# A change to a kernel

A Trainium2 kernel in Tile for eight cores. Each change is traced through the code before it is run; then its result is given, and at the end why.

## The inputs

From the reference program:

~~~python
kernel_name = 'mk_hybrid_d1_jaxref_r8_21788d'
~~~

The reference program's inputs, by name, type and shape, before any split over the cores:

~~~text
L0_attn_a_x: bfloat16 [2, 1024, 256]
L0_attn_a_wq: bfloat16 [256, 256]
L0_attn_a_wk: bfloat16 [256, 64]
L0_attn_a_wv: bfloat16 [256, 64]
L0_attn_a_wo: bfloat16 [256, 256]
L0_attn_b_Wq: bfloat16 [256, 256]
L0_attn_b_bq: bfloat16 [256]
L0_attn_b_Wk: bfloat16 [256, 256]
L0_attn_b_bk: bfloat16 [256]
L0_attn_b_Wv: bfloat16 [256, 256]
L0_attn_b_bv: bfloat16 [256]
L0_attn_b_Wo: bfloat16 [256, 256]
L0_attn_b_bo: bfloat16 [256]
L0_ffn_w_gate_up: bfloat16 [2048, 256]
L0_ffn_w_down: bfloat16 [256, 1024]
~~~

## The kernel

This version passes the check below.

~~~python
from itertools import chain
import ml_dtypes
import numpy as np
import concourse.bass as bass
import concourse.tile as tile
from concourse import mybir
BF = mybir.dt.bfloat16
F32 = mybir.dt.float32
F16 = mybir.dt.float16
ACTF = mybir.ActivationFunctionType
ALU = mybir.AluOpType
AX = mybir.AxisListType
NEG = -1.0e30
PARTS = ((0, 128), (128, 256))
SPLIT = 4
BANKS = (((0, 1, 2, 3),), ((0, 1, 2, 3), (4, 5, 6, 7)))
def pieces(part, bank):
    lo, hi = PARTS[part]
    out, off = [], 0
    for j in BANKS[part][bank]:
        q0 = max(lo, 32 * j)
        out.append((j, off, q0 - lo, hi - q0))
        off += hi - q0
    return out, off
def _f16(a):
    return np.ascontiguousarray(a).astype(np.float16)
def _tables():
    freq = 10000.0 ** (-(np.arange(4) * (2.0 / 8)))
    row = np.arange(128) % 32
    d, quad = row // 4, row % 4
    sign = np.where(d % 2 == 0, -1.0, 1.0)
    def tab(pos, is_b):
        ph = pos[None, :] * freq[d // 2][:, None]
        return np.where(is_b[:, None], sign[:, None] * np.sin(ph), np.cos(ph))
    tk = tab(np.arange(1024).astype(np.float64), quad % 2 == 1)
    percore = np.zeros((4, 128, 256))
    mask = np.zeros((4, 128, 288))
    kap = np.arange(128)
    tau = np.arange(128) % 32
    kb = 4 * (kap % 32) + kap // 32
    for i in range(4):
        percore[i] = tab(4.0 * np.arange(256) + i, quad >= 2)
        mask[i, :, 0:128] = np.where(kap[None] <= 4 * tau[:, None] + i, 0, NEG)
        mask[i, :, 128:256] = np.where(kb[None] <= 4 * tau[:, None] + i, 0, NEG)
        mask[i, :, 256:288] = tau[:, None] == np.arange(32)[None]
    return _f16(tk), _f16(percore), mask.astype(ml_dtypes.bfloat16)
class Side:
    def __init__(self, gen):
        self.gen, self.over = gen, False
    def step(self):
        if not self.over:
            self.over = next(self.gen, self) is self
    def drain(self):
        while not self.over:
            self.step()
def input_shard_spec():
    return {"L0_attn_a_x": ("core_a", None, None)}
def kernel(tc, ins, outs):
    _Kernel(tc, ins, outs).run()
class _Kernel:
    def __init__(self, tc, ins, outs):
        self.tc, self.nc, self.ins, self.out = tc, tc.nc, ins, outs[0]
    def run(self):
        tc, nc = self.tc, self.nc
        with (
            tc.sbuf_pool(name="const", bufs=1) as cp,
            tc.sbuf_pool(name="work", bufs=2) as wp,
            tc.psum_pool(name="ps", bufs=1) as pp,
            tc.tile_pool(name="dram", bufs=1, space=bass.MemoryType.DRAM) as dp,
            nc.allow_non_contiguous_dma(reason="small bias loads"),
        ):
            self.cp, self.wp, self.pp, self.dp = cp, wp, pp, dp
            self.loads()
            self.acc = pp.tile([128, 2, 256], F32, name="acc", tag="acc", bufs=1)
            nc.vector.memset(self.acc[:], 0.0)
            self.nacc = 0
            self.pend = []
            self.done = 0
            with tc.manual_schedule(engines={mybir.EngineType.PE, mybir.EngineType.DVE, mybir.EngineType.Activation, mybir.EngineType.Pool}):
                self.body()
    def drive(self, main, side):
        for _ in main:
            side.step()
    def body(self):
        side = Side(chain(self.project_a(), self.early(8, self.take("OTa"), self.wox, self.take("x_own"), "a")))
        side.step()
        self.drive(self.attention_a(0), side)
        self.drive(self.attention_a(1), side)
        side.drain()
        self.side = None
        self.done = 0
        self.tail_a()
        self.drive(self.attention_b(0), self.side)
        self.drive(self.attention_b(1), self.side)
        self.side.drain()
        self.tail_b()
    def take(self, name):
        return lambda: getattr(self, name)
    def loads(self):
        nc, cp, ins = self.nc, self.cp, self.ins
        tk_np, pc_np, mk_np = _tables()
        mk_d = nc.inline_tensor(mk_np, "masks")
        tk_d = nc.inline_tensor(tk_np, "rope_k")
        pc_d = nc.inline_tensor(pc_np, "percore")
        id_d = nc.inline_tensor(_f16(np.eye(128)), "ident")
        idb_d = nc.inline_tensor(np.eye(128).astype(ml_dtypes.bfloat16), "identb")
        self.pid = nc.partition_id()
        self.i = i = self.pid % 4
        self.b = self.pid // 4
        x = ins["L0_attn_a_x"]
        self.x_all = cp.tile([128, 8, 256], BF, name="x_all")
        xv = x[0].rearrange("(j p) d -> p j d", p=128)
        self.w3 = cp.tile([128, 2, 384], BF, name="w3")
        self.xT = cp.tile([128, 2, 1024], BF, name="xT")
        self.tk = cp.tile([128, 1024], F16, name="tk")
        self.pc = cp.tile([128, 256], F16, name="pc")
        self.mk = cp.tile([128, 288], BF, name="mk")
        self.ident = cp.tile([128, 128], F16, name="ident")
        S = SPLIT
        nc.sync.dma_start(out=self.x_all[:, 0:S], in_=xv[:, 0:S])
        for k, (n, a, b) in enumerate((("wk", 256, 320), ("wq", 0, 256), ("wv", 320, 384))):
            nc.scalar.dma_start(out=self.w3[:, :, a:b], in_=ins["L0_attn_a_" + n].rearrange("(c p) n -> p c n", p=128))
        nc.sync.dma_start_transpose(out=self.xT[:, :, 0 : 128 * S], in_=x[0, 0 : 128 * S])
        self.identb = cp.tile([128, 128], BF, name="identb")
        nc.scalar.dma_start(out=self.identb[:], in_=idb_d[:])
        nc.scalar.dma_start(out=self.tk[:], in_=tk_d[:])
        nc.sync.dma_start(out=self.x_all[:, S:8], in_=xv[:, S:8])
        nc.sync.dma_start_transpose(out=self.xT[:, :, 128 * S :], in_=x[0, 128 * S :])
        nc.sync.dma_start(out=self.ident[:], in_=id_d[:])
        nc.gpsimd.dma_start(
            out=self.pc[:], in_=pc_d[bass.ds(i, 1)].rearrange("o p f -> (o p) f")
        )
        nc.gpsimd.dma_start(
            out=self.mk[:], in_=mk_d[bass.ds(i, 1)].rearrange("o p f -> (o p) f")
        )
        self.ones = cp.tile([128, 128], BF, name="ones")
        nc.vector.memset(self.ones[:], 1.0 / 256)
        self.eps = cp.tile([128, 1], F32, name="eps")
        nc.vector.memset(self.eps[:], 1e-5)
        self.half = cp.tile([128, 8], F32, name="half")
        nc.vector.memset(self.half[:], -0.5)
        self.vauga = cp.tile([128, 8, 8, 32], BF, name="vauga")
        nc.vector.memset(self.vauga[:, :, :, 8:32], 1.0)
        warm = self.pp.tile([128, 128], F32, name="warm", tag="s", bufs=3)
        for _ in range(60):
            nc.tensor.matmul(warm[:], self.ones[:], self.ones[:], start=True, stop=True)
        zero = self.zero = cp.tile([128, 1024], BF, name="zero")
        nc.gpsimd.memset(zero[:], 0.0)
        self.on = [cp.tile([128, 16, 32], F16, name=f"on{k}") for k in range(2)]
        self.bqk = cp.tile([128, 2, 4], BF, name="bqk")
        self.bvc = cp.tile([128, 4], BF, name="bvc")
        self.wox = cp.tile([128, 8, 256], BF, name="wox")
        for t in (self.wox, *self.on, self.bqk, self.bvc):
            nc.gpsimd.memset(t[:], 0.0)
        self.KTb = [cp.tile([128, 2, 512], F16, name=f"KTb{a}") for a in range(2)]
        self.hB = [cp.tile([128, 2, 512], F16, name=f"hB{a}") for a in range(2)]
        self.OTb = cp.tile([128, 4, 256], F16, name="OTb")
        self.vaugb = cp.tile([128, 8, 16, 32], BF, name="vaugb")
        self.rs = cp.tile([128, 8], F32, name="rsx")
        wo = ins["L0_attn_a_wo"].rearrange("(L g s d) n -> L g d s n", L=2, g=4, s=4)
        for L in range(2):
            for g in range(4):
                nc.sync.dma_start(out=self.wox[32 * g : 32 * g + 8, 4 * L : 4 * L + 4], in_=wo[L, g])
        self.wgu = cp.tile([128, 2, 2048], BF, name="wgu")
        nc.sync.dma_start_transpose(out=self.wgu[:], in_=ins["L0_ffn_w_gate_up"][:])
        self.wd = cp.tile([128, 8, 256], BF, name="wd")
        nc.sync.dma_start_transpose(out=self.wd[:], in_=ins["L0_ffn_w_down"][:])
        self.wkb, self.wvb = (cp.tile([128, 2, 256], BF, name=n) for n in ("wkb", "wvb"))
        nc.sync.dma_start_transpose(out=self.wkb[:], in_=ins["L0_attn_b_Wk"][:])
        nc.sync.dma_start_transpose(out=self.wvb[:], in_=ins["L0_attn_b_Wv"][:])
        self.wqb = cp.tile([128, 2, 512], BF, name="wqb")
        pad = self.dp.tile([512, 256], BF, name="padWq")
        nc.sync.dma_start(out=pad[:].rearrange("(p c) f -> p (c f)", p=128), in_=zero[:, 0:1024])
        for c in range(2):
            for p in range(2):
                nc.sync.dma_start(
                    out=pad[:].rearrange("(t g q d) n -> t g q (d n)", t=4, g=4, q=2)[2 * c + p, :, p],
                    in_=ins["L0_attn_b_Wq"].rearrange("(c g p d) n -> c g p (d n)", c=2, g=4, p=2)[c, :, p],
                )
        nc.sync.dma_start_transpose(out=self.wqb[:], in_=pad[:])
        pad = self.dp.tile([256, 512], BF, name="padWo")
        nc.sync.dma_start(out=pad[:].rearrange("(p c) f -> p (c f)", p=128), in_=zero[:, 0:1024])
        for c in range(2):
            for p in range(2):
                nc.sync.dma_start(
                    out=pad[:].rearrange("n (t g r) -> n t g r", t=4, g=4)[:, 2 * c + p, :, 0:16],
                    in_=ins["L0_attn_b_Wo"].rearrange("n (c g p d) -> n c g p d", c=2, g=4, p=2)[:, c, :, p],
                )
        self.wob = cp.tile([128, 4, 256], BF, name="wob")
        nc.sync.dma_start_transpose(out=self.wob[:], in_=pad[:])
        nc.sync.dma_start(out=self.bqk[:, 1, 0:2], in_=ins["L0_attn_b_bk"].rearrange("(c r) -> r c", c=2))
        bq, bv = (
            ins["L0_attn_b_" + n].rearrange("(c g p d) -> g p d c", c=2, g=4, p=2) for n in ("bq", "bv")
        )
        for g in range(4):
            for p in range(2):
                r = 32 * g + 16 * p
                nc.sync.dma_start(
                    out=self.bqk[r : r + 16, 0].rearrange("d (c p) -> d c p", p=2)[:, :, p], in_=bq[g, p]
                )
                nc.sync.dma_start(
                    out=self.bvc[32 * g : 32 * g + 16].rearrange("d (c p) -> d c p", p=2)[:, :, p], in_=bv[g, p]
                )
        self.bo = cp.tile([128, 256], BF, name="bo")
        nc.sync.dma_start(out=self.bo[:], in_=ins["L0_attn_b_bo"][:].partition_broadcast(128))
    def ybank(self, shape, name):
        return self.pp.tile(shape, F32, name=name, tag="y", bufs=1)
    def slot(self, shape, dt=F32, name="s"):
        return self.pp.tile(shape, dt, name=name, tag="s", bufs=3)
    def heat(self, n):
        ps = self.slot([128, 512], F32, "heat")
        for _ in range(n):
            self.nc.tensor.matmul(ps[:], self.zero[:, 0:128], self.zero[:, 0:512], start=True, stop=True)
    def ln(self, src, tag, act=False):
        nc, wp = self.nc, self.wp
        st = wp.tile([128, 6], F32, name="st" + tag, bufs=1)
        mv = wp.tile([128, 2], F32, name="mv" + tag, bufs=1)
        rs = wp.tile([128, 2], F32, name="rs" + tag, bufs=1)
        h = wp.tile([128, 256], F16, name="h" + tag, bufs=1)
        nc.vector.bn_stats(st[:], src)
        nc.vector.bn_aggr(mv[:], st[:])
        nc.gpsimd.tensor_scalar(rs[:, 0:1], mv[:, 1:2], 1e-5, None, ALU.add)
        nc.gpsimd.tensor_tensor(rs[:, 0:1], rs[:, 0:1], self.half[:, 0:1], ALU.pow)
        if act:
            nc.gpsimd.tensor_scalar(rs[:, 1:2], mv[:, 0:1], rs[:, 0:1], -1.0, ALU.mult, ALU.mult)
        yield
        if act:
            nc.scalar.activation(h[:], src, ACTF.Identity, bias=rs[:, 1:2], scale=rs[:, 0:1])
        else:
            nc.vector.tensor_scalar(h[:], src, mv[:, 0:1], rs[:, 0:1], ALU.subtract, ALU.mult)
        return h
    def turn(self, dst, h):
        nc = self.nc
        ps = self.slot([128, 2, 128], F16, "tp")
        for c in range(2):
            nc.tensor.transpose(ps[:, c], h[:, 128 * c : 128 * c + 128], self.ident[:])
        nc.scalar.copy(dst[:], ps[:])
    def attend(self, part, T, hd, kt, qt, vaug, kv_of, ot, mask, scale):
        banks = BANKS[part]
        for t in range(T):
            half = self.nacc % 2
            self.nacc += 1
            for b in range(len(banks)):
                p = self.scores(part, t, b, kt, qt, mask, scale)
                self.pend.append((part, t, b, p, half, hd, vaug, kv_of, ot, b == len(banks) - 1))
                if len(self.pend) > 2:
                    self.pv(*self.pend.pop(0))
                yield
    def warm(self, n):
        for k in range(n):
            for g in range(4):
                nc = self.nc
                nc.tensor.matmul(
                    self.acc[32 * g : 32 * g + 32, k % 2, 160:256],
                    self.zero[:, 0:32],
                    self.zero[:, 0:96],
                    start=False,
                    stop=False,
                    skip_group_check=True,
                )
    def flush(self):
        while self.pend:
            self.pv(*self.pend.pop(0))
    def scores(self, part, t, b, kt, qt, mask, scale):
        nc, wp = self.nc, self.wp
        lo, hi = PARTS[part]
        pcs, W = pieces(part, b)
        ps = [self.slot([128, 2, 512]) for _ in range(2)]
        for j, off, q0, w in pcs:
            diag = 32 * j >= lo
            for g in range(4) if diag else ():
                nc.tensor.matmul(
                    ps[g // 2][:, g % 2, off : off + 32],
                    mask[32 * g : 32 * g + 32],
                    self.mk[32 * g : 32 * g + 32, 256:288],
                    start=True,
                    stop=False,
                    skip_group_check=True,
                )
            for g in range(4):
                nc.tensor.matmul(
                    ps[g // 2][:, g % 2, off : off + w],
                    kt(g, t, j),
                    qt[32 * g : 32 * g + 32, t, q0:],
                    start=not diag,
                    stop=True,
                    skip_group_check=True,
                )
        out = []
        for pair in range(2):
            p = wp.tile([128, 2, W], BF, name="p", tag=f"p{W}", bufs=8)
            nc.scalar.activation(p[:], ps[pair][:, :, 0:W], ACTF.Exp, scale=scale)
            out.append(p)
        return out
    def pv(self, part, t, b, p, half, hd, vaug, kv_of, ot, last):
        nc, wp = self.nc, self.wp
        lo, hi = PARTS[part]
        nq = hi - lo
        acc = self.acc[:, half]
        jl = hi // 32 - 1
        pcs, W = pieces(part, b)
        for j, off, q0, w in pcs:
            for g in range(4):
                nc.tensor.matmul(
                    acc[32 * g : 32 * g + 32, q0:nq],
                    vaug[:, j, kv_of(g, t)],
                    p[g // 2][:, g % 2, off : off + w],
                    start=(j == 0),
                    stop=(j == jl),
                    skip_group_check=True,
                )
        self.warm(1)
        if not last or t % 2 == 0:
            return
        nb = nq // 32
        tr = wp.tile([128, 2 * nb, 32], F32, name="tr", tag=f"tr{part}")
        for k in range(2):
            nc.vector.transpose(
                tr[:, nb * k : nb * k + nb].rearrange("p a b -> p (a b)"), self.acc[:, k, 0:nq]
            )
        rl = wp.tile([128, 2 * nb, 1], F32, name="rl", tag=f"rl{part}")
        nc.vector.reciprocal(rl[:], tr[:, :, hd : hd + 1])
        on = self.on[t // 2 % 2]
        nc.vector.tensor_tensor(
            on[:, 0 : 2 * nb, 0:hd], tr[:, :, 0:hd], rl[:].to_broadcast([128, 2 * nb, hd]), ALU.mult
        )
        for k in range(2):
            nc.vector.transpose(
                ot[:, t - 1 + k, lo:hi], on[:, nb * k : nb * k + nb].rearrange("p a b -> p (a b)")
            )
        self.done += 2
    def out_proj(self, a, ts):
        T, ot, w, _, _ = self.stage
        for t in ts:
            self.nc.tensor.matmul(
                self.yo[:, a],
                ot[:, t, 128 * a : 128 * a + 128],
                w[:, t],
                start=(t == 0),
                stop=(t == T - 1),
                skip_group_check=True,
            )
    def early(self, T, ot, w, x0, tag):
        nc, cp = self.nc, self.cp
        while self.done < T:
            yield
        yield
        ot, x0 = ot(), x0()
        self.stage = T, ot, w, x0, tag
        self.yo = self.ybank([128, 2, 256], "yo")
        x1 = self.x1 = cp.tile([128, 2, 256], F32, name="x1" + tag)
        for t in range(0, T, 2):
            self.out_proj(0, (t, t + 1))
            yield
        nc.vector.tensor_tensor(x1[:, 0], self.yo[:, 0], x0[:, 0], ALU.add)
        yield
        h = yield from self.ln(x1[:, 0], tag + "0")
        yield
        hT = self.hT = [cp.tile([128, 2, 128], F16, name=f"hT{tag}{a}") for a in range(2)]
        self.turn(hT[0], h)
        yield
        for t in range(0, T - 2, 2):
            while self.done < min(T + t + 4, 2 * T - 2):
                yield
            self.out_proj(1, (t, t + 1))
            yield
    def finish(self, g):
        try:
            next(g)
        except StopIteration as e:
            return e.value
    def late(self, dst, then):
        nc, wp, cp = self.nc, self.wp, self.cp
        T, ot, w, x0, tag = self.stage
        x1 = self.x1
        hT = self.hT
        hm = [wp.tile([128, 8, 128], BF, name=f"hm{tag}{a}", bufs=1) for a in range(2)]
        gu, th = {}, {}
        def gate_up(a, st):
            ps = gu[a, st] = self.slot([128, 2, 512], F32, "gu")
            for m in range(4):
                for k in range(2):
                    o = 1024 * k + 128 * (4 * st + m)
                    for c in range(2):
                        nc.tensor.matmul(
                            ps[:, k, 128 * m : 128 * m + 128],
                            self.wgu[:, c, o : o + 128],
                            hT[a][:, c],
                            start=(c == 0),
                            stop=(c == 1),
                        )
            t = th[a, st] = wp.tile([128, 512], F32, name="th", tag="th", bufs=3)
            nc.scalar.activation(t[:], ps[:, 0], ACTF.Tanh, scale=0.5)
        def stt(a, st, dt=F32):
            sg = wp.tile([128, 512], dt, name="sg", tag="sg" + str(dt))
            nc.vector.scalar_tensor_tensor(sg[:], th[a, st][:], 1.0, gu[a, st][:, 0], ALU.add, ALU.mult)
            return sg
        def mult(a, st, sg, eng=None, up=None):
            o = hm[a][:, 4 * st : 4 * st + 4].rearrange("p m q -> p (m q)")
            (eng or nc.vector).tensor_tensor(o, sg[:], gu[a, st][:, 1] if up is None else up[:], ALU.mult)
        def down(a, st):
            for m in range(4 * st, 4 * st + 4):
                nc.tensor.matmul(
                    y[:, a], hm[a][:, m], self.wd[:, m], start=(m == 0), stop=(m == 7), skip_group_check=True
                )
        def residual(a):
            nc.vector.scalar_tensor_tensor(dst[:, a], y[:, a], 0.5, x1[:, a], ALU.mult, ALU.add)
        self.pv(*self.pend.pop(0))
        gate_up(0, 0)
        self.pv(*self.pend.pop(0))
        gate_up(0, 1)
        up = wp.tile([128, 512], BF, name="up", bufs=1)
        nc.scalar.copy(up[:], gu[0, 1][:, 1])
        sg = stt(0, 0)
        self.out_proj(1, (T - 2, T - 1))
        self.heat(3)
        nc.vector.tensor_tensor(x1[:, 1], self.yo[:, 1], x0[:, 1], ALU.add)
        g = self.ln(x1[:, 1], tag + "1")
        next(g)
        mult(0, 0, sg)
        h = self.finish(g)
        self.heat(4)
        y = self.ybank([128, 2, 256], "y")
        self.turn(hT[1], h)
        down(0, 0)
        sg = stt(0, 1, BF)
        mult(0, 1, sg, nc.gpsimd, up)
        gate_up(1, 0)
        down(0, 1)
        gate_up(1, 1)
        residual(0)
        g = then(0)
        next(g)
        mult(1, 0, stt(1, 0))
        down(1, 0)
        next(g)
        mult(1, 1, stt(1, 1))
        down(1, 1)
        residual(1)
        for _ in chain(g, then(1)):
            pass
    def project_a(self):
        nc, cp, wp = self.nc, self.cp, self.wp
        x = self.ins["L0_attn_a_x"]
        cm = self.slot([128, 384])
        for c in range(2):
            nc.tensor.matmul(cm[:], self.ones[:], self.w3[:, c], start=(c == 0), stop=(c == 1))
        wck = cp.tile([128, 2, 128], F16, name="wck")
        wcq = cp.tile([128, 2, 256], F16, name="wcq")
        def stats(a, b):
            mv = wp.tile([128, b - a, 2], F32, name="mvx", tag=f"mvx{a}", bufs=1)
            st = wp.tile([128, b - a, 6], F32, name="stx", tag=f"stx{a}", bufs=1)
            for j in range(a, b + 1):
                if j < b:
                    nc.vector.bn_stats(st[:, j - a], self.x_all[:, j])
                if j > a:
                    nc.vector.bn_aggr(mv[:, j - a - 1], st[:, j - a - 1])
            return mv
        rs = self.rs
        tkr = cp.tile([128, 1024], F16, name="tkr")
        pcr = cp.tile([128, 256], F16, name="pcr")
        xTo = cp.tile([128, 2, 256], BF, name="xTo")
        def spread(a, b):
            rh = wp.tile([128, 2, b - a], BF, name="rh", tag=f"rh{a}", bufs=1)
            nc.vector.tensor_copy(rh[:, 0], rs[:, a:b])
            nc.vector.tensor_tensor(rh[:, 1], rs[:, a:b], rh[:, 0], ALU.subtract)
            bc = self.slot([128, 8, 128]) if a == 0 else self.ybank([128, 4, 128], "bc")
            for j in range(b - a):
                for h in range(2):
                    nc.tensor.matmul(
                        bc[:, j],
                        rh[:, h, j : j + 1].to_broadcast([128, 128]),
                        self.identb[:],
                        start=(h == 0),
                        stop=(h == 1),
                    )
            return bc[:, 0 : b - a].rearrange("p j f -> p (j f)")
        def tables(a, b, bcf):
            nc.vector.tensor_tensor(tkr[:, 128 * a : 128 * b], self.tk[:, 128 * a : 128 * b], bcf, ALU.mult)
            nc.vector.tensor_tensor(
                pcr[:, 32 * a : 32 * b], self.pc[:, 32 * a : 32 * b], self.owned(bcf), ALU.mult
            )
        mv0 = stats(0, SPLIT)
        nc.scalar.activation(rs[:, 0:SPLIT], mv0[:, :, 1], ACTF.Sqrt, bias=self.eps[:])
        nc.vector.reciprocal(rs[:, 0:SPLIT], rs[:, 0:SPLIT])
        bcf = spread(0, SPLIT)
        nc.vector.tensor_tensor(
            wck[:], self.w3[:, :, 256:], cm[:, 256:].unsqueeze(1).to_broadcast([128, 2, 128]), ALU.subtract
        )
        nc.vector.tensor_tensor(
            wcq[:], self.w3[:, :, 0:256], cm[:, 0:256].unsqueeze(1).to_broadcast([128, 2, 256]), ALU.subtract
        )
        tables(0, SPLIT, bcf)
        wkx = cp.tile([128, 2, 2, 4, 8, 4], F16, name="wkx")
        for c in range(2):
            o = wkx[:, c].rearrange("p L g d (r q) -> p (L g d) r q", r=2)
            w = wck[:, c, 0:64]
            nc.scalar.copy(o[:, :, :, 0], w.unsqueeze(2).to_broadcast([128, 64, 2]))
            oe = wkx[:, c].rearrange("p L g (e f) (r q) -> p (L g e) f r q", f=2, r=2)
            we = w.rearrange("p (e f) -> p e f", f=2)
            for f in range(2):
                nc.scalar.copy(oe[:, :, f, :, 1], we[:, :, 1 - f : 2 - f].to_broadcast([128, 32, 2]))
        wqx = cp.tile([128, 2, 2, 4, 4, 8, 4], F16, name="wqx")
        for s in range(4):
            o = wqx[:, :, :, s].rearrange("p c L g d q -> p (c L) g d q")
            w = wcq[:].rearrange("p c (L g s d) -> p (c L) g s d", L=2, g=4, s=4)[:, :, :, s]
            nc.gpsimd.tensor_copy(o[:, :, :, :, 0:2], w.unsqueeze(4).to_broadcast([128, 4, 4, 8, 2]))
            we = w.rearrange("p k g (e f) -> p k g e f", f=2)
            oe = o.rearrange("p k g (e f) q -> p k g e f q", f=2)
            for f in range(2):
                nc.gpsimd.tensor_copy(
                    oe[:, :, :, :, f, 2:4], we[:, :, :, :, 1 - f : 2 - f].to_broadcast([128, 4, 4, 4, 2])
                )
        n0 = PARTS[0][1]
        for c in range(2):
            nc.scalar.copy(xTo[:, c, 0:n0], self.owned(self.xT[:, c, 0 : 4 * n0]))
        KT = self.KTa = cp.tile([128, 2, 1024], F16, name="KTa")
        QT = self.QTa = cp.tile([128, 8, 256], F16, name="QTa")
        self.OTa = cp.tile([128, 8, 256], F16, name="OTa")
        def key(L, a, b, ps, c):
            nc.tensor.matmul(
                ps, wkx[:, c, L].rearrange("p g d q -> p (g d q)"), self.xT[:, c, a:b], start=(c == 0), stop=(c == 1)
            )
        def keyout(L, a, b, ps):
            nc.vector.tensor_tensor(KT[:, L, a:b], ps, tkr[:, a:b], ALU.mult)
        def query(t0, n, part, ps):
            lo, hi = PARTS[part]
            for k in range(n):
                L, s = divmod(t0 + k, 4)
                for c in range(2):
                    nc.tensor.matmul(
                        ps[:, (hi - lo) * k : (hi - lo) * (k + 1)],
                        wqx[:, c, L, s].rearrange("p g d q -> p (g d q)"),
                        xTo[:, c, lo:hi],
                        start=(c == 0),
                        stop=(c == 1),
                    )
        def queryout(t0, n, part, ps):
            lo, hi = PARTS[part]
            nc.vector.tensor_tensor(
                QT[:, t0 : t0 + n, lo:hi],
                ps.rearrange("p (n q) -> p n q", n=n),
                pcr[:, lo:hi].unsqueeze(1).to_broadcast([128, n, hi - lo]),
                ALU.mult,
            )
        def values(a, b):
            vps = self.ybank([128, 8, 64], "vps")
            for j in range(a, b):
                for c in range(2):
                    nc.tensor.matmul(
                        vps[:, j - a],
                        self.xT[:, c, 128 * j : 128 * j + 128],
                        wck[:, c, 64:128],
                        start=(c == 0),
                        stop=(c == 1),
                    )
            return vps
        def valuesout(a, b, vps):
            nc.vector.tensor_tensor(
                self.vauga[:, a:b, :, 0:8],
                vps[:, 0 : b - a].rearrange("p j (k d) -> p j k d", d=8),
                rs[:, a:b].unsqueeze(2).unsqueeze(3).to_broadcast([128, b - a, 8, 8]),
                ALU.mult,
            )
        t = self.x_own = cp.tile([128, 2, 256], BF, name="x_own")
        xo = x.rearrange("o (t r) d -> (o r) t d", r=4)
        for a in range(2):
            nc.gpsimd.dma_start(
                out=t[:, a],
                in_=xo[bass.ds(self.i, 1), 128 * a : 128 * a + 128].rearrange("o t d -> (o t) d"),
            )
        def y(n):
            ps = self.ybank([128, 512], "pps")
            return ps, ps[:, 0:n]
        nc.gpsimd.memset(self.vaugb[:, :, :, 16:32], 1.0)
        def y(n):
            ps = self.ybank([128, 512], "pps")
            return ps, ps[:, 0:n]
        def k_piece(L, a, ps):
            for c in range(2):
                key(L, 512 * a, 512 * a + 512, ps, c)
            keyout(L, 512 * a, 512 * a + 512, ps)
        def q_piece(t0, part):
            _, ps = y(512)
            query(t0, 4, part, ps)
            queryout(t0, 4, part, ps)
        k_piece(0, 0, self.slot([128, 512], F32, "kps")[:])
        ps = self.slot([128, 512], F32, "qps")
        query(0, 4, 0, ps[:])
        queryout(0, 2, 0, ps[:, 0:256])
        yield
        queryout(2, 2, 0, ps[:, 256:512])
        valuesout(0, SPLIT, values(0, SPLIT))
        yield
        k_piece(1, 0, y(512)[1])
        mv1 = stats(SPLIT, 8)
        for c in range(2):
            nc.gpsimd.tensor_copy(xTo[:, c, n0:], self.owned(self.xT[:, c, 4 * n0 :]))
        nc.gpsimd.tensor_scalar(rs[:, SPLIT:], mv1[:, :, 1], 1e-5, None, ALU.add)
        nc.gpsimd.tensor_tensor(rs[:, SPLIT:], rs[:, SPLIT:], self.half[:, SPLIT:], ALU.pow)
        yield
        yield
        q_piece(4, 0)
        yield
        yield
        bcf = spread(SPLIT, 8)
        tables(SPLIT, 8, bcf)
        yield
        q_piece(0, 1)
        yield
        k_piece(0, 1, y(512)[1])
        yield
        yield
        valuesout(SPLIT, 8, values(SPLIT, 8))
        yield
        k_piece(1, 1, y(512)[1])
        yield
        q_piece(4, 1)
        yield
    def owned(self, ap):
        return ap.rearrange("p (t r) -> p t r", r=4)[:, :, bass.ds(self.i, 1)].rearrange("p t o -> p (t o)")
    def attention_a(self, part):
        KT = self.KTa
        return self.attend(
            part, 8, 8,
            lambda g, t, j: KT[32 * g : 32 * g + 32, t // 4, 128 * j : 128 * j + 128],
            self.QTa[:, :, 128 * part : 128 * part + 128], self.vauga, lambda g, t: 4 * (t // 4) + g, self.OTa,
            self.mk[:, 0:128], 8 ** -0.5,
        )
    def tail_a(self):
        nc, cp, wp = self.nc, self.cp, self.wp
        x2 = self.x2 = cp.tile([128, 2, 256], F32, name="x2")
        hT3 = [cp.tile([128, 2, 128], F16, name=f"hT3{a}") for a in range(2)]
        self.hG = [cp.tile([128, 8, 256], F16, name=f"hG{a}") for a in range(2)]
        self.QTb = [cp.tile([128, 4, 128], F16, name=f"QTb{a}") for a in range(2)]
        def queries(a):
            ps = self.slot([128, 4, 128], F32, "qb")
            for t in range(4):
                for k in range(2):
                    nc.tensor.matmul(
                        ps[:, t],
                        self.wqb[:, k, 128 * t : 128 * t + 128],
                        hT3[a][:, k],
                        start=(k == 0),
                        stop=(k == 1),
                    )
            return ps
        def queries_out(a, ps):
            nc.vector.tensor_tensor(
                self.QTb[a][:], ps[:], self.bqk[:, 0].unsqueeze(2).to_broadcast([128, 4, 128]), ALU.add
            )
        def send(a, h):
            self.turn(hT3[a], h)
            self.bcast(self.hG[a], hT3[a][:].rearrange("p c f -> p (c f)"), f"h{a}")
        def then(a):
            g = self.ln(x2[:, a], f"x{a}", act=(a == 0))
            next(g)
            if a == 0:
                yield
                send(a, self.finish(g))
                yield
                self.qps = queries(a)
                return
            queries_out(0, self.qps)
            h = self.finish(g)
            self.heat(3)
            self.start_b()
            send(a, h)
            queries_out(a, queries(a))
            self.start_b()
        self.late(x2, then)
    def start_b(self):
        if self.side is None:
            self.side = Side(chain(self.project_b(), self.early(4, self.take("OTb"), self.wob, self.take("x2b"), "b")))
        self.side.step()
    def project_b(self):
        nc, cp, wp = self.nc, self.cp, self.wp
        KT, hB = self.KTb, self.hB
        def gather(a):
            src = self.hG[a][:, bass.ds(self.b * 4, 4)].rearrange("p r (c j f) -> p r c j f", c=2, f=32)
            for c in range(2):
                nc.vector.tensor_copy(
                    hB[a][:, c].rearrange("p (j r f) -> p j r f", r=4, f=32), src[:, :, c].rearrange("p r j f -> p j r f")
                )
        def key(c, a, ps):
            for k in range(2):
                nc.tensor.matmul(
                    ps, self.wkb[:, k, 128 * c : 128 * c + 128], hB[a][:, k], start=(k == 0), stop=(k == 1)
                )
        def keyout(c, a, ps):
            o, bias = KT[a][:, c], self.bqk[:, 1, c : c + 1]
            if c + a == 0:
                nc.scalar.activation(o, ps, ACTF.Identity, bias=bias)
            else:
                nc.vector.tensor_scalar(o, ps, bias, None, ALU.add)
        def values(j0, ps):
            for j in range(2):
                b = 128 * (j0 % 4 + j)
                for c in range(2):
                    nc.tensor.matmul(
                        ps[:, j], hB[j0 // 4][:, c, b : b + 128], self.wvb[:, c], start=(c == 0), stop=(c == 1)
                    )
            nc.vector.tensor_copy(
                self.vaugb[:, j0 : j0 + 2, :, 0:16], ps[:].rearrange("p k (h d) -> p k h d", d=16)
            )
        def y():
            return self.ybank([128, 2, 256], "yb")
        gather(0)
        ps = self.slot([128, 2, 512], F32, "kb")
        for c in range(2):
            key(c, 0, ps[:, c])
        yield
        for c in range(2):
            keyout(c, 0, ps[:, c])
        values(0, y())
        yield
        values(2, self.slot([128, 2, 256], F32, "vb"))
        yield
        yield
        gather(1)
        for c in range(2):
            yield
            ps = self.ybank([128, 512], "kb")
            key(c, 1, ps[:])
            keyout(c, 1, ps[:])
        yield
        values(4, y())
        yield
        values(6, y())
        yield
        ps = self.ybank([128, 256], "bvo")
        for t in range(4):
            nc.tensor.matmul(
                ps[:], self.bvc[:, t : t + 1].to_broadcast([128, 128]), self.wob[:, t], start=(t == 0), stop=(t == 3)
            )
        bvo = wp.tile([128, 256], F32, name="bvo", bufs=1)
        nc.vector.tensor_tensor(bvo[:], ps[:], self.bo[:], ALU.add)
        self.x2b = cp.tile([128, 2, 256], F32, name="x2b")
        nc.gpsimd.tensor_tensor(
            self.x2b[:], self.x2[:], bvo[:].unsqueeze(1).to_broadcast([128, 2, 256]), ALU.add
        )
    def bcast(self, every, mine, stream):
        n = mine.shape[0]
        with self.tc.collective(
            replica_groups=[list(range(8))], shared_outs=[every[:]], sems=1, stream=stream
        ) as cc:
            (recv,) = cc.sems
            cc.remote_dma_broadcast_einops(every[:], mine, remote_sem=recv, repeat="R p f -> S p R f")
            cc.wait_inc(recv, 16, acquire=[every[:]])
    def attention_b(self, part):
        KT = self.KTb
        return self.attend(
            part, 4, 16,
            lambda g, t, j: KT[j // 4][32 * g : 32 * g + 32, t // 2, 128 * (j % 4) : 128 * (j % 4) + 128],
            self.QTb[part], self.vaugb, lambda g, t: 8 * (t // 2) + 2 * g + t % 2, self.OTb,
            self.mk[:, 128:256], 0.25,
        )
    def tail_b(self):
        nc, cp = self.nc, self.cp
        xo = cp.tile([128, 2, 256], BF, name="xo")
        ov = self.out.rearrange("b (a p i) d -> b a p i d", a=2, i=4)
        def then(a):
            G = cp.tile([128, 8, 256], BF, name=f"G{a}")
            if a == 0:
                yield
            self.bcast(G, xo[:, a], f"o{a}")
            if a == 0:
                yield
            Gv = G[:].rearrange("p (b i) d -> p b i d", b=2)
            for b in range(2):
                (nc.sync, nc.scalar)[b * a].dma_start(out=ov[b, a], in_=Gv[:, b])
        self.late(xo, then)
~~~

## The check

Each version is built for the chip and then run in the instruction-level simulator with its race detector on. The run must end, and the outputs must be finite and agree with the reference within bounds. A version can fail by a data race, a semaphore race, a deadlock, NaN or inf, wrong values, a read of memory that it has not written, or a refusal by the build. The simulator fills memory that was never written with NaN and refuses most reads of bytes that still belong to an earlier tile. Tile gives a tile its slot at its first write; tiles of one tag take their slots in the order in which the code first writes them, while other ready work may be reordered; a deadlock over slots is found when the kernel is built.

## Change 1, to the kernel above

~~~diff
--- before.py
+++ after.py
@@ -88,7 +88,6 @@
         self.drive(self.attention_a(1), side)
         side.drain()
         self.side = None
-        self.done = 0
         self.tail_a()
         self.drive(self.attention_b(0), self.side)
         self.drive(self.attention_b(1), self.side)
@@ -405,14 +404,14 @@
                 )
         def residual(a):
             nc.vector.scalar_tensor_tensor(dst[:, a], y[:, a], 0.5, x1[:, a], ALU.mult, ALU.add)
-        self.pv(*self.pend.pop(0))
         gate_up(0, 0)
         self.pv(*self.pend.pop(0))
+        self.pv(*self.pend.pop(0))
         gate_up(0, 1)
+        self.out_proj(1, (T - 2, T - 1))
         up = wp.tile([128, 512], BF, name="up", bufs=1)
         nc.scalar.copy(up[:], gu[0, 1][:, 1])
         sg = stt(0, 0)
-        self.out_proj(1, (T - 2, T - 1))
         self.heat(3)
         nc.vector.tensor_tensor(x1[:, 1], self.yo[:, 1], x0[:, 1], ALU.add)
         g = self.ln(x1[:, 1], tag + "1")
@@ -460,10 +459,12 @@
         tkr = cp.tile([128, 1024], F16, name="tkr")
         pcr = cp.tile([128, 256], F16, name="pcr")
         xTo = cp.tile([128, 2, 256], BF, name="xTo")
-        def spread(a, b):
+        def halves(a, b):
             rh = wp.tile([128, 2, b - a], BF, name="rh", tag=f"rh{a}", bufs=1)
             nc.vector.tensor_copy(rh[:, 0], rs[:, a:b])
             nc.vector.tensor_tensor(rh[:, 1], rs[:, a:b], rh[:, 0], ALU.subtract)
+            return rh
+        def spread(a, b, rh):
             bc = self.slot([128, 8, 128]) if a == 0 else self.ybank([128, 4, 128], "bc")
             for j in range(b - a):
                 for h in range(2):
@@ -483,7 +484,7 @@
         mv0 = stats(0, SPLIT)
         nc.scalar.activation(rs[:, 0:SPLIT], mv0[:, :, 1], ACTF.Sqrt, bias=self.eps[:])
         nc.vector.reciprocal(rs[:, 0:SPLIT], rs[:, 0:SPLIT])
-        bcf = spread(0, SPLIT)
+        bcf = spread(0, SPLIT, halves(0, SPLIT))
         nc.vector.tensor_tensor(
             wck[:], self.w3[:, :, 256:], cm[:, 256:].unsqueeze(1).to_broadcast([128, 2, 128]), ALU.subtract
         )
@@ -585,31 +586,42 @@
             query(t0, 4, part, ps)
             queryout(t0, 4, part, ps)
         k_piece(0, 0, self.slot([128, 512], F32, "kps")[:])
-        ps = self.slot([128, 512], F32, "qps")
-        query(0, 4, 0, ps[:])
-        queryout(0, 2, 0, ps[:, 0:256])
-        yield
-        queryout(2, 2, 0, ps[:, 256:512])
-        valuesout(0, SPLIT, values(0, SPLIT))
+        ps = self.slot([128, 128], F32, "qps")[:]
+        query(0, 1, 0, ps)
+        queryout(0, 1, 0, ps)
+        yield
+        vps = values(0, SPLIT)
+        ps = vps.rearrange("p j f -> p (j f)")[:, 256:384]
+        query(1, 1, 0, ps)
+        queryout(1, 1, 0, ps)
+        valuesout(0, SPLIT, vps)
+        yield
+        ps = y(256)[1]
+        query(2, 2, 0, ps)
+        queryout(2, 2, 0, ps)
+        for c in range(2):
+            nc.gpsimd.tensor_copy(xTo[:, c, n0:], self.owned(self.xT[:, c, 4 * n0 :]))
+        mv = [stats(j, j + 1) for j in (4,)]
         yield
         k_piece(1, 0, y(512)[1])
-        mv1 = stats(SPLIT, 8)
-        for c in range(2):
-            nc.gpsimd.tensor_copy(xTo[:, c, n0:], self.owned(self.xT[:, c, 4 * n0 :]))
-        nc.gpsimd.tensor_scalar(rs[:, SPLIT:], mv1[:, :, 1], 1e-5, None, ALU.add)
+        mv += [stats(j, j + 1) for j in (5,)]
+        yield
+        q_piece(4, 0)
+        yield
+        mv += [stats(j, j + 1) for j in (6, 7)]
+        for j in range(4):
+            nc.gpsimd.tensor_scalar(rs[:, SPLIT + j : SPLIT + j + 1], mv[j][:, :, 1], 1e-5, None, ALU.add)
         nc.gpsimd.tensor_tensor(rs[:, SPLIT:], rs[:, SPLIT:], self.half[:, SPLIT:], ALU.pow)
         yield
         yield
-        q_piece(4, 0)
-        yield
-        yield
-        bcf = spread(SPLIT, 8)
+        rh = halves(SPLIT, 8)
+        yield
+        bcf = spread(SPLIT, 8, rh)
         tables(SPLIT, 8, bcf)
         yield
         q_piece(0, 1)
         yield
         k_piece(0, 1, y(512)[1])
-        yield
         yield
         valuesout(SPLIT, 8, values(SPLIT, 8))
         yield
@@ -663,14 +675,16 @@
                 return
             queries_out(0, self.qps)
             h = self.finish(g)
-            self.heat(3)
+            self.heat(9)
             self.start_b()
             send(a, h)
-            queries_out(a, queries(a))
+            self.more_queries = lambda: queries_out(a, queries(a))
+            self.start_b()
             self.start_b()
         self.late(x2, then)
     def start_b(self):
         if self.side is None:
+            self.done = 0
             self.side = Side(chain(self.project_b(), self.early(4, self.take("OTb"), self.wob, self.take("x2b"), "b")))
         self.side.step()
     def project_b(self):
@@ -706,10 +720,10 @@
         def y():
             return self.ybank([128, 2, 256], "yb")
         gather(0)
+        yield
         ps = self.slot([128, 2, 512], F32, "kb")
         for c in range(2):
             key(c, 0, ps[:, c])
-        yield
         for c in range(2):
             keyout(c, 0, ps[:, c])
         values(0, y())
@@ -718,6 +732,7 @@
         yield
         yield
         gather(1)
+        self.more_queries()
         for c in range(2):
             yield
             ps = self.ybank([128, 512], "kb")
~~~

### Trace

1. The diff, hunk by hunk.
 - `body`: drops `self.done = 0` before `tail_a`. `start_b` now does this reset when it creates the side generator.
 - `late`: both remaining `pv` calls come after `gate_up(0, 0)`. `out_proj(1, (T - 2, T - 1))` moves ahead of the `up` copy. Touches `acc`, tag "s", `yo`.
 - `spread`: split into `halves` (SBUF `rh`) and `spread(a, b, rh)`.
 - `project_a`: first queries in pieces of 1, 1 and 2; the second shares the `vps` bank at columns 256:384; single-column `stats` with tags `mvx4`..`mvx7`; yields moved.
 - `then(1)`: `heat(9)`, deferred `more_queries`, a third `start_b`.
 - `project_b`: a yield after `gather(0)` replaces the one after the keys; `self.more_queries()` follows `gather(1)`.

2. Does the `done` reset lose or gain a count? After `attention_a(1)`, `pend` holds (t=7, b=0) and (t=7, b=1). Both are popped in `late`, before `then(1)` reaches `start_b`. So `done` goes 14 to 16, then 0. In `attention_b`, part 0 reaches 4 when `pv` of its t=3 runs, and part 1 reaches 6 with t=3 still pending. `early` needs 4, then min(8, 6) = 6. Both are met before `drain`, so the drain ends.

3. Does the moved `pv` disturb anything in `late`? The order of `pv` calls is unchanged, and `gate_up` writes "s" slots, not `acc`. On PE the order is gate_up 00, pv, pv, gate_up 01, out_proj. `out_proj` reads `ot[:, 6:8, 128:256]`, written by the vector transposes of the second `pv`, which is issued earlier. The sequence of "s" tiles (gu, gu, heat, heat, tp) is the same as before. Closed.

4. `project_b`: is `more_queries` set before its use? It is set in `then(1)` after `send(1)`. Side segments are: 1 `gather(0)`; 2 keys, keyouts, `values(0)`; 3 `values(2)`; 4 empty; 5 `gather(1)` and `more_queries`. Segments 1 to 3 run in `then(1)`; segment 5 runs after main t=1 of part 0. Part 1 first reads `QTb[1]` four main trips into the drive, after segment 5. `key(0,1)` is segment 6 and `key(1,1)` is segment 7; part 1 bank 1 reads the first at main trip 6, after segment 8. Values 4 and 6 are segments 8 and 9; `pv(1, 0, 1)` is at main trip 8, after segment 10. Closed.

5. Does the shared `vps` bank corrupt the values? `vps` is [128, 8, 64] fp32, 2 KiB, one bank; `values(0, 4)` fills columns 0:256. `query(1, 1, 0, ps)` writes 256:384 with `start=(c == 0)`. The Trainium skill (PSUM) says `first_mm` clears bits over the bank, not data. All value groups are complete by then, so the clear harms nothing. `vps.rearrange` is called on a tile, not on a slice; the language allows `tensor.rearrange`.

6. `stats(j, j + 1)`: for a=4, trip j=4 runs `bn_stats(st[:, 0])` and trip j=5 runs `bn_aggr(mv[:, 0], st[:, 0])`. The four tags are distinct. `mv[j][:, :, 1]` is [128, 1], matching `rs[:, 4 + j : 5 + j]`. These Pool operands are SBUF. `rh` is written by `halves(4, 8)` after the `pow`. Closed.

7. Segments of `project_a` by yield, new version:
 - 1: `k_piece(0,0)`, query t=0.
 - 2: query t=1, values 0..3.
 - 3: query t=2,3, xTo, stats 4.
 - 4: `k_piece(1,0)`, stats 5.
 - 5: `q_piece(4, 0)`.
 - 6: stats 6,7 and `pow`.
 - 7: empty (the second of two context yields).
 - 8: `rh = halves(SPLIT, 8)`.
 - 9: `spread`, `tables`.
 - 10: `q_piece(0, 1)`.
 - 11: `k_piece(0, 1)`.
 - 12: values 4..7.
 - 13: `k_piece(1, 1)`.
 - 14: `q_piece(4, 1)`.

8. Main side: `side.step()` runs segment 1. `drive` is `for _ in main: side.step()`, and `attend` issues `scores` before its yield, so main trip m runs after segment m. Trip 1 reads QT t=0 (segment 1). Trip 2 reads t=1 (segment 2). Trips 3 and 4 read t=2,3 (segment 3). Trip 5 reads QT t=4 (segment 5) and KT L=1 (segment 4). Trip 3 runs `pv` of t=0, with values from segment 2. Part 0 closes.

9. Part 1: is `QTa[:, 0, 128:256]` written before trip 9? `attention_a(0)` has eight trips with one bank, so eight steps follow, ending with segment 9. No step lies between the two `drive` calls. Trip 9 is `scores(1, 0, 0)`. `pieces(1, 0)` gives (0, 0, 0, 128), so `qt[32 * g : 32 * g + 32, t, q0:]` reads `QTa[:, 0, 128:256]`. Its only writer is `queryout(0, 4, 1, ...)` in `q_piece(0, 1)`, segment 10, issued after trip 9.

10. Old count for comparison: `q_piece(0, 1)` was in segment 8 and `k_piece(0, 1)` in segment 9, both in time. The new order adds two segments in front of the first.

11. Does anything put the later write first? Dependencies follow the traced accesses: the read is traced first, so the write becomes a write-after-read and waits. PE and DVE are under `manual_schedule`. Hence the order is fixed, with no race and no cycle.

12. The same holds one trip later. Trip 10 is bank 1 of t=0, reading `kt(g, 0, j)` for j=4..7, that is `KTa[:, 0, 512:1024]`. Its writer is segment 11. It is late by one as well. `pv` of that bank comes at trip 12, after segment 12, which is in time.

13. What do the bytes hold? `QTa` is a `cp` tile with `bufs=1`, and its t=0, 128:256 region has no memset and no earlier writer; nothing printed shows an earlier tile in those bytes. The simulator's fill is NaN. The matmul puts NaN into the score slot, `ACTF.Exp` carries it into `p`, and `pv` sums it into `acc`. The reciprocal, `OTa` and `x1` follow, and the broadcast takes it to every core.

14. Weighing: the certain fault, on every schedule, is the one-step lateness of `q_piece(0, 1)`, with `k_piece(0, 1)` behind it. Nothing earlier in the program fails. The cause is a read ahead of the write inside an already allocated tile, so the expected symptom is NaN arising in the scores of part 1. A report naming the unwritten read itself is the near alternative.

Verdict before the run: it produces NaN or inf (chance of passing: 4 in 100).

### Result

The version read memory that it had not written, or went out of bounds.

~~~text
concourse.bass_interp.WorkerFailure: Worker process crashed during simulation: 1 (exit code 1), 2 (exit code 1), 3 (exit code 1), 4 (exit code 1), 5 (exit code 1), 6 (exit code 1), 7 (exit code 1), 8 (exit code 1)
Worker 1 raised RuntimeError: Attempt to read data for sbuf tensor QTa_334 (id: 49) accessed memory that's uninitialized
(The other workers' errors are in this exception's `raised`, and on stderr.)
~~~

## Trying a fix

Steps 9 and 12 found it: `QTa_334`, uninitialized, is `QTa[:, 0, 128:256]` read at trip 9, before segment 10; `KTa` is late at trip 10. Both writers must come one segment earlier. Dropping segment 7, which is empty, moves both and leaves `halves` apart from `spread`.

~~~diff
--- before.py
+++ after.py
@@ -614,5 +614,4 @@
         nc.gpsimd.tensor_tensor(rs[:, SPLIT:], rs[:, SPLIT:], self.half[:, SPLIT:], ALU.pow)
         yield
-        yield
         rh = halves(SPLIT, 8)
         yield
~~~

`q_piece(0, 1)` becomes segment 9 and `k_piece(0, 1)` segment 10, just ahead of trips 9 and 10. Values 4..7 come in segment 11 for the `pv` at trip 12; the last two pieces are segments 12 and 13, before trips 17 and 18. Each "y" tile is still used up inside its own segment. What remains is a fault hidden in the moved `late` or `project_b` lines; their counts hold, so a pass is likely. Chance of passing: 91 in 100.

The patched version passed the check.

The passing run confirms that one `yield` was enough and that the late key piece was mended with it; it was not run on a chip. The patch cures the fault. It gives up the empty segment between `pow` and `halves`; deleting the `yield` between `halves` and `spread` would give the same count. In the forecast, "Each "y" tile is still used up inside its own segment" is false of `yo`, which `early` holds into `late`.

## Why change 1 failed

The rule comes from the order in which the code issues its accesses: a read traced before its only write has no producer to wait for. Before the change, fewer yields stood ahead of the two pieces, so both writes were issued first. A chip would be harmed (not run): the matmul would use whatever those bytes held, and the later write cannot correct it.

The trace in hindsight. The cause was right, but the kind of failure was not: the trace forecast NaN, while the message shows a refused read. Step 9 decided it, on step 7's count, which holds on recount.

Step 13 is false from "The matmul puts NaN into the score slot" to "the broadcast takes it to every core": the simulator stopped at the uninitialized read, so none of that chain ran. Step 14 is false in "the expected symptom is NaN arising in the scores of part 1"; its "near alternative" was the outcome.

The result settles the doubt between those two. Step 12's second fault is absent from the patched version; the message does not report it.

To carry over. When yields are added or removed, or pieces are moved, in a side generator stepped once per main trip, number the segments against the first trip that reads each piece, the first trip of the next part included. In this run a read traced ahead of its tile region's only write was refused as uninitialized before any NaN could spread.
